# A change to a kernel

A Trainium2 kernel in raw Bass. Each change is traced through the code before it is run; then its result is given, and at the end why.

## The inputs

From the reference program:

~~~python
kernel_name = 'mk_conv_attn_hybrid_d2_conv_nchw512_r2_15d6fb'
~~~

The reference program's inputs, by name, type and shape:

~~~text
x: float32 [4, 256, 32, 32]
L0_conv_Wq: float32 [32, 256]
L0_conv_bq: float32 [32]
L0_conv_Wk: float32 [32, 256]
L0_conv_bk: float32 [32]
L0_conv_Wv: float32 [256, 256]
L0_conv_bv: float32 [256]
L0_conv_alpha: float32 [1]
L1_attn_proxy: float32 [16, 256]
L1_ffn_gate_w: float32 [8, 256]
L1_ffn_w1: float32 [8, 256, 1024]
L1_ffn_b1: float32 [8, 1024]
L1_ffn_w2: float32 [8, 1024, 256]
L1_ffn_b2: float32 [8, 256]
~~~

## The kernel

This version passes the check below. Parts that the changes do not touch are left out, as marked.

~~~python
from contextlib import ExitStack
import concourse.bass as bass
from concourse import mybir
from concourse.alu_op_type import AluOpType as ALU
F32 = mybir.dt.float32
F32R = mybir.dt.float32r
BF16 = mybir.dt.bfloat16
I32 = mybir.dt.int32
U32 = mybir.dt.uint32
ACT = mybir.ActivationFunctionType
AX = mybir.AxisListType
P = 128
B, C, N = 4, 256, 1024
KT = C // P
IT = N // P
NT = B * IT
TOK = B * N
MID = 32
HALF = 512
NP = 16
E, F = 8, 1024
EXT = NP + E
CW = C + EXT
VW = CW + EXT
XW = C + E
EARLY = 2
# ... lines 27 to 35 stand in the diff
W2AT = 2 * KT * F
# ... lines 37 to 40 left out
def wait_apart(eng, sem, value):
    eng.wait_ge(sem, value)
    eng.nop(nofuse=True)
def mm3(eng, out, lhs, rhs, first, last):
    (lh, ll), (rh, rl) = lhs, rhs
    eng.matmul(out, ll, rh, start=first, stop=False)
    eng.matmul(out, lh, rl, start=False, stop=False)
    return eng.matmul(out, lh, rh, start=False, stop=last)
# ... lines 49 to 52 left out
class Tokens:
    def __init__(self, keep, sem):
# ... lines 55 to 59 left out
        self.top, self.total = keep("tok_top", [P, NT]), keep("tok_total", [P, NT])
# ... lines 61 to 64 left out
    def mean_var(self, dve, lo, hi, n, last_part=True):
# ... lines 66 to 114 left out
    def whole_weights(self, pool, lo, hi, n):
        weights = self.weights[:, lo:hi, :]
        pool.wait_ge(self.total_d, n * 2 + 2)
        pool.tensor_tensor(weights, weights, self.total[:, lo:hi].unsqueeze(2).to_broadcast([P, hi - lo, NP]),
                           ALU.mult).then_inc(self.weights_d, 1)
# ... lines 120 to 125 left out
def build(nc, x_ch, x_tok, wqk3, bqk3, wv_t, wv, bv, bv_t, alpha, proxy_t, gate_t, w1, b1_t, w2, b2, out):
    wsplit = nc.dram_tensor("wsplit", [E, P, WROW], F32, kind="Internal").ap()
    normed = nc.dram_tensor("normed", [TOK + PAD, XW], F32, kind="Internal").ap()
    with ExitStack() as outer:
        def sem(name):
            return outer.enter_context(nc.semaphore(name))
        def keep(name, shape, dt=F32):
            return outer.enter_context(nc.sbuf_tensor(name, shape, dt))
        tok = Tokens(keep, sem)
        wbuf = keep("wbuf", [P, 2, WROW], F32R)
        ident = keep("ident", [P, P])
        fixed = Fixed(keep)
        raw = keep("raw", [P, 2 * B * XW])
        xraw = raw[:, 0:KT * N].rearrange("p (k n) -> p k n", k=KT)
        xn = raw[:, :].rearrange("p (q b d) -> p q b d", q=2, b=B)
        stage_a(nc, sem, tok, wbuf, ident, fixed, xraw, wsplit, normed, proxy_t, gate_t,
                x_ch, x_tok, wqk3, bqk3, wv_t, wv, bv, bv_t, alpha, w1, w2)
# ... lines 143 to 150 stand in the diff
        def sb(name, shape, dt=F32):
            return ctx.enter_context(nc.sbuf_tensor(name, shape, dt))
        xh, xl = sb("xh", [P, KT, N], F32R), sb("xl", [P, KT, N], F32R)
        wqh, wql = sb("wqh", [P, 2, KT, 3 * MID], F32R), sb("wql", [P, 2, KT, 3 * MID], F32R)
# ... lines 155 to 162 left out
        bv_col, ones, bv_wide = prob[:, 0, 0:KT], prob[:, 0, P:2 * P], prob[:, 1, 0:KT * P].rearrange("p (k n) -> p k n", k=KT)
# ... lines 164 to 199 left out
        def _(sp):
# ... lines 201 to 217 left out
            def store(i, par, part):
                at = slice(part * W2AT, (part + 1) * W2AT)
# ... lines 220 to 479 left out
        def _(pe):
# ... lines 481 to 499 left out
            def project_qk(b, kind):
# ... lines 501 to 506 left out
                for n in range(N // HALF):
                    cols = slice(n * HALF, (n + 1) * HALF)
# ... lines 509 to 512 left out
            def image(b, more):
                pe.wait_ge(pt_ok, done(b * IT - 1))
                def project_v(ch):
# ... lines 516 to 519 left out
                    for j in range(2):
                        dst = ps_pt[1][:, j * HALF:j * HALF + VW] if ch % 2 == 0 else ps_o[:, j, 0:VW]
                        rows = slice((2 * ch + j) * P, (2 * ch + j + 1) * P)
# ... lines 523 to 526 left out
                def score(it):
# ... lines 528 to 530 left out
                    for n in range(N // HALF):
                        cols = slice(n * HALF, (n + 1) * HALF)
# ... lines 533 to 567 left out
            project_qk(0, 0)
# ... lines 569 to 575 stand in the diff
        def ps(name, shape):
            return ctx.enter_context(nc.psum_tensor(name, shape, F32))
# ... lines 578 to 584 stand in the diff
        prod_in, weight_in = sb("prod_in", [P, B, 2 * NP]), sb("weight_in", [P, B, 2 * NP])
# ... lines 586 to 594 left out
        top, top_id = sb("top", [P, B, 8]), sb("top_id", [P, B, 8], U32)
# ... lines 596 to 602 left out
        place_f, place_i = sb("place_f", [P, KB]), sb("place_i", [P, KB], I32)
        spot_i, spot = sb("spot_i", [P, 2, KB], I32), sb("spot", [P, 2, KB])
        gap, gap_exp, gap_den = sb("gap", [P, B]), sb("gap_exp", [P, B]), sb("gap_den", [P, B])
        share, hot_share = sb("share", [P, 2, B]), sb("hot_share", [P, 2, B, E])
# ... lines 607 to 617 stand in the diff
        ps_rank = ps_turn[:, 2 * P:2 * P + B * E]
        ps_count = ps_a[:, 0:E]
        def sems(names):
            return [sem("b_" + n) for n in names.split()]
        const0, routing_set, zeroed, second_in, biases_in = sems("const0 routing_set zeroed second_in biases_in")
        prep_d, turn_in, turn_mm, turned_d, x1_d = sems("prepared turn_in turn_mm turned x_normed")
        a_mm, state_mm, out_mm, rank_mm, rec_mm = sems("a_mm state_mm out_mm rank_mm rec_mm")
        attn_d, state_d, tok_d, stat2_d, mv2_d, raw_d, mg_d = sems("attn state tok stats2 mean_var2 raw_logit mean_gate")
        logit_d, top_d, gap_d, topid_d, topf_d, hot_d, chose_d, rank_d = sems(
            "logit top gap top_id top_f hot chose rank")
        var2_d, inv2_d, shift2_d, gap2_d, gexp_d, den_d, w1_d, w2_d, hs_d, combined = sems(
            "var2 inv_std2 shift2 gap2 gap_exp gap_den share1 share2 hot_share combined")
        newly_d, count_d, hotrank_d, placef_d, placei_d, spoti_d, spot_d = sems(
            "newly count hot_rank place_f place_i spot_i spot")
        lane_d, lane_tile_d, lane_part_d, tile_d, cell_d = sems("lane lane_tile lane_part tile_no cell")
        x2_d, tok_out = sems("x2 tok_out")
        x2_out = sems("x2_out0 x2_out1")
        counted, table_step, decode_step = sems("counted table_step decode_step")
# ... lines 636 to 638 left out
        def middle_and_end(eng, body):
# ... lines 640 to 642 left out
            for i in range(CH - 2, CH + 2):
                body(i, i % 2)
        block = ctx.enter_context(nc.Block())
        out_v = out[0:TOK, :].rearrange("(b c p) d -> c p b d", b=B, p=P)
        normed_v = normed[0:TOK, :].rearrange("(b c p) d -> c p b d", b=B, p=P)
        @block.sync
        def _(sp):
            sp.dma_start(wbuf[:, 1, 0:W2AT].bitcast(F32), wsplit[0, :, 0:W2AT]).then_inc(second_in, 16)
            sp.dma_start(bias1[:, :, :], b1_t).then_inc(biases_in, 16)
            sp.dma_start(bias2[:, :, :].rearrange("p e c -> p (e c)"),
                         b2.rearrange("e c -> (e c)").partition_broadcast(P)).then_inc(biases_in, 16)
            def body(i, par):
                if exists(i - 1):
                    wait_apart(sp, combined, done(i - 1))
                    wait_apart(sp, x2_d, done(i - 1))
                    sp.dma_start(normed_v[bass.ds(i - 1, 1)].rearrange("a p b d -> p (a b) d"), x2[:, 1 - par]).then_inc(x2_out[1 - par], 16)
                if exists(i):
                    wait_apart(sp, tok_d, done(i))
                    sp.dma_start(out_v[bass.ds(i, 1)].rearrange("a p b d -> p (a b) d"),
                                 chunk_tiles(tok, i)).then_inc(tok_out, 16)
            for i in range(0, 2):
                body(i, i % 2)
            middle_and_end(sp, body)
            sp.wait_ge(tok_out, 16 * CH)
            for s in x2_out:
                sp.wait_ge(s, 8 * CH)
            sp.wait_ge(biases_in, 32)
            sp.wait_ge(second_in, 16)
        @block.gpsimd
        def _(pool):
            for s in (prep_d, turn_in, var2_d, inv2_d, shift2_d, gap2_d, w2_d, hs_d, combined, newly_d, count_d, tile_d):
                pool.sem_inc(s, CREDIT)
            def prepare(c, par):
# ... lines 676 to 690 left out
                pool.tensor_copy(inv_shift[:, par], tok.inv_shift[:, :, :].rearrange("p s (b c) -> p s b c", b=B)[
                    :, :, :, bass.ds(c, 1)].rearrange("p s b a -> p s (b a)")).then_inc(prep_d, 1)
# ... lines 693 to 718 left out
            def normalise(c):
# ... lines 720 to 722 left out
                pool.tensor_tensor(inv2[:, :], mv2[:, :, 1], fixed.eps[:, :].to_broadcast([P, B]), ALU.add).then_inc(var2_d, 1)
                pool.wait_ge(var2_d, done(c))
                pool.tensor_tensor(inv2[:, :], inv2[:, :], fixed.minus_half[:, :].to_broadcast([P, B]), ALU.pow).then_inc(inv2_d, 1)
                pool.wait_ge(inv2_d, done(c))
                pool.tensor_tensor(shift2[:, :], shift2[:, :], inv2[:, :], ALU.mult).then_inc(shift2_d, 1)
            def body(i, par):
                if exists(i - 1):
                    relative_gap(i - 1)
                if exists(i + 2):
                    prepare(i + 2, par)
                if exists(i - 1):
                    combine(i - 1, 1 - par)
                    count(i - 1, 1 - par)
                if exists(i):
                    normalise(i)
                if exists(i - 1):
                    next_tile(i - 1)
# ... lines 740 to 742 left out
            body(-2, 0)
            pool.wait_ge(zeroed, 4)
# ... lines 745 to 757 stand in the diff
                pool.iota(dst, pattern=pattern, base=base, channel_multiplier=channel, allow_small_or_imprecise_dtypes=True)
            pool.iota(records[:, CELLS:COLS], pattern=[[0, (COLS - CELLS) // 2], [P, 2]], base=TOK, channel_multiplier=1
# ... lines 760 to 769 left out
        def _(act):
# ... lines 771 to 788 left out
            def evacuate_turned(c, par):
# ... lines 790 to 792 left out
                for b in range(B):
                    rows = slice(b * 2 * NP, b * 2 * NP + NP)
# ... lines 795 to 806 left out
            def body(i, par):
                if exists(i - 1):
                    act.wait_ge(gap2_d, done(i - 1))
                    act.activation(gap_exp[:, :], gap[:, :], ACT.Exp).then_inc(gexp_d, 1)
                if exists(i + 2):
                    first_norm(i + 2, par)
                if exists(i - 1):
                    second_norm(i - 1, 1 - par)
                if exists(i + 2):
                    evacuate_turned(i + 2, par)
                if exists(i - 1):
                    number_lanes(i - 1, 1 - par)
# ... lines 819 to 828 left out
        def _(dve):
# ... lines 830 to 915 left out
            def mark(c, par):
# ... lines 917 to 919 left out
                for k in range(2):
                    last = dve.tensor_tensor(hot[:, par, k], expert_id[:, :].unsqueeze(1).to_broadcast([P, B, E]),
# ... lines 922 to 925 left out
            def body(i, par):
# ... lines 927 to 956 left out
            def make_table():
                n = 0
                def then(instruction):
                    nonlocal n
                    n += 1
# ... lines 962 to 995 stand in the diff
                    dve.wait_ge(decode_step, n)
                dve.wait_ge(rec_mm, done(CH - 1))
                then(dve.scalar_tensor_tensor(out=empty[:, :], in0=ps_rec[:, 0:CELLS], scalar=0.0, in1=padding_id[:, :],
                                              op0=ALU.is_equal, op1=ALU.mult), 1)
# ... lines 1000 to 1019 left out
        def _(pe):
# ... lines 1021 to 1030 left out
            def attend(c, par):
# ... lines 1032 to 1038 left out
                for b in range(B):
                    at = b * STRIDE - b * 2 * NP
# ... lines 1041 to 1073 left out
            def body(i, par):
                if exists(i):
                    output(i, par)
                if exists(i - 1):
                    rank_choices(i - 1, 1 - par)
                if isinstance(i, int) and i == CH + 1:
                    pe.wait_ge(count_d, done(CH - 1))
                    pe.wait_ge(attn_d, done(CH - 1))
                    pe.matmul(ps_count, ones[:, :], counts_m[:, :], start=True, stop=True).then_inc(counted, 1)
                if exists(i + 1):
                    attend(i + 1, 1 - par)
                if exists(i + 2):
                    turn(i + 2)
                if exists(i - 2):
                    record(i - 2, par)
            for i in range(-2, 2):
# ... lines 1090 to 1093 left out
                    pe.wait_ge(routing_set, 2)
# ... lines 1095 to 1101 stand in the diff
        def ps(name, shape):
            return ctx.enter_context(nc.psum_tensor(name, shape, F32))
        SLOT, LEAD = 4, 3
        BANKS = FT // 2
        from_row, to_row = sb("from_row", [P, SLOT, 2], I32), sb("to_row", [P, 2, 2], I32)
        x = sb("x_rows", [P, SLOT, 2, XW])
        share = sb("x_share", [P, SLOT, 2])
        xth, xtl = sb("xth", [P, 2, KT, PAIR], F32R), sb("xtl", [P, 2, KT, PAIR], F32R)
        g = sb("g", [P, FT, PAIR])
        gh, gl = sb("gh", [P, 2, FT, PAIR], F32R), sb("gl", [P, 2, FT, PAIR], F32R)
        yb, y = sb("yb", [P, 2, C]), sb("y", [P, 2, 2, C])
        ps_h = ps("ps_h", [P, BANKS, 2, PAIR])
        ps_x = ps("ps_x", [P, KT, PAIR])
        ps_y = [ps(f"ps_y{i}", [P, 2, C]) for i in range(2)]
        w1_in, w2_in = [sem(f"c_w1_in{par}") for par in range(2)], sem("c_w2_in")
        x_in = [sem(f"c_x_in{i}") for i in range(SLOT)]
# ... lines 1118 to 1123 stand in the diff
            return u * BANKS + (q + 1 + CREDIT * BANKS)
        def halves(u, s):
            return u * 2 + (s + 1 + CREDIT * 2)
        def steps(eng, body, lo, hi, end):
# ... lines 1128 to 1160 stand in the diff
                sp.dma_start(wbuf[:, slot % 2, 0:W2AT].bitcast(F32),
                             wsplit[bass.ds(e, 1)].rearrange("a p w -> (a p) w")[:, 0:W2AT],
                             cond=changed).then_inc(w1_in[slot % 2], 16)
            def second_layer(t):
                first, nxt = entry(sp, T_FIRST, t, 1), entry(sp, T_NEXT, t, E - 1)
                buffer = entry(sp, T_BUFFER, t, 1)
                wait_apart(sp, y_mm, done(t - 1))
                if later(t, 1):
                    wait_apart(sp, w2_in, t * 16)
# ... lines 1170 to 1195 stand in the diff
                pool.tensor_copy(from_row[:, slot, :], records[:, bass.ds(column, 2)]).then_inc(from_d, 1)
                if later(u, SLOT):
                    wait_apart(pool, xt_mm, done(u - SLOT))
                    wait_apart(pool, share_d, done(u - SLOT))
                wait_apart(pool, from_d, done(u))
                for s in range(2):
# ... lines 1202 to 1208 stand in the diff
                pool.tensor_copy(to_row[:, par, :], records[:, bass.ds(column, 2)]).then_inc(to_d, 1)
                wait_apart(pool, y_d, done(u))
                wait_apart(pool, to_d, done(u))
                for s in range(2):
# ... lines 1213 to 1225 stand in the diff
        @block.scalar
# ... lines 1227 to 1253 stand in the diff
        def _(dve):
            for s in (xl_d, yb_d, y_d, share_d):
# ... lines 1256 to 1303 stand in the diff
        def _(pe):
            for s in (xt_mm, y_mm):
                pe.sem_inc(s, CREDIT)
            pe.sem_inc(h_mm, CREDIT * BANKS)
# ... lines 1308 to 1342 stand in the diff
                            pe.wait_ge(gl_d, halves(u, f // (FT // 2)))
                        last = mm3(pe, ps_y[par][:, s, :], (gh[:, par, f, rows], gl[:, par, f, rows]), (wh[:, f], wl[:, f]),
# ... lines 1345 to 1360 stand in the diff
def kernel(x, L0_conv_Wq, L0_conv_bq, L0_conv_Wk, L0_conv_bk, L0_conv_Wv, L0_conv_bv, L0_conv_alpha,
# ... lines 1362 to 1365 left out
    flat = np.asarray(x).reshape(B, C, N)
# ... lines 1367 to 1394 left out
~~~

## The check

Each version is built for the chip and then run in the instruction-level simulator with its race detector on. The run must end, and the outputs must be finite and agree with the reference within bounds. A version can fail by a data race, a semaphore race, a deadlock, NaN or inf, wrong values, a read of memory that it has not written, or a refusal by the build. The simulator fills memory that was never written with NaN and refuses most reads of bytes that still belong to an earlier tile. The race detector takes semaphore waits and drains, with what follows from them, as order. Queue order serves between TensorE's matmuls and transposes, except in the row-tile case below; on another engine it does not order a compute instruction's write after an earlier compute instruction's read, whatever the distance. It also counts as data races, when nothing orders them, two engines on one PSUM bank and 32-partition quadrant, reads included; two matmuls from different row tiles of one tiling mode into one bank and quadrant; and two Pool instructions in which different Q7 cores both read or both write the same 16 partitions, the cores being counted from each operand's start partition. A wait on an engine's compute instruction covers its earlier compute instructions. Most reads of SBUF or PSUM bytes last written under another tensor's name are refused, padding included.

## Change 1, to the kernel above

~~~diff
--- before.py
+++ after.py
@@ -27,9 +27,15 @@
 FT = F // P
 CAP = TOK
 PAIR = 2 * P
-PAIRS = 2 * TOK // PAIR + E - 1
-USUAL = 2 * TOK // PAIR + E // 2
-COLS = (E * CAP + E * PAIR) // P
+PERIOD = 8
+LONE = PERIOD - 1
+LONES = E // 2
+FULL = 2 * TOK // PAIR
+USUAL = FULL + LONES
+FULL_TOP = FULL + E - 2
+PAIRS = FULL_TOP + E
+REST = FULL_TOP + LONES
+COLS = (E * CAP + (E + E // 2) * PAIR) // P
 CELLS = E * CAP // P
 PAD = PAIR
 WROW = 2 * KT * F + 2 * FT * C
@@ -143,8 +149,14 @@
         tabs = keep("tabs", [P, 7, PAIRS], I32)
         bias1, bias2 = keep("bias1", [P, E, FT]), keep("bias2", [P, E, C])
         records = keep("records", [P, COLS], I32)
-        stage_b(nc, sem, tok, wbuf, wsplit, ident, fixed, xn, tabs, bias1, bias2, records, normed, b1_t, b2, out)
-        stage_c(nc, sem, wbuf, ident, tabs, bias1, bias2, records, wsplit, normed, out)
+        count_i, n_pairs = keep("count_i", [P, E], I32), keep("n_pairs", [P, E])
+        ends = keep("ends", [P, E])
+        pair_experts = keep("pair_experts", [P, PAIRS])
+        expert_id = keep("expert_id", [P, E])
+        stage_b(nc, sem, tok, wbuf, wsplit, ident, fixed, xn, tabs, bias1, bias2, records, count_i, n_pairs, ends,
+                pair_experts, expert_id, normed, b1_t, b2, out)
+        stage_c(nc, sem, wbuf, ident, tabs, bias1, bias2, records, count_i, n_pairs, ends, pair_experts, expert_id,
+                wsplit, normed, out)
 def stage_a(nc, sem, tok, wbuf, ident, fixed, xraw, wsplit, normed, proxy_t, gate_t,
             x_ch, x_tok, wqk3, bqk3, wv_t, wv, bv, bv_t, alpha, w1, w2):
     with ExitStack() as ctx:
@@ -569,7 +581,8 @@
             project_qk(0, 1)
             pe.wait_ge(wsm_ok, 2)
             images(pe, image)
-def stage_b(nc, sem, tok, wbuf, wsplit, ident, fixed, xn, tabs, bias1, bias2, records, normed, b1_t, b2, out):
+def stage_b(nc, sem, tok, wbuf, wsplit, ident, fixed, xn, tabs, bias1, bias2, records, count_i, n_pairs, ends,
+            expert, expert_id, normed, b1_t, b2, out):
     with ExitStack() as ctx:
         def sb(name, shape, dt=F32):
             return ctx.enter_context(nc.sbuf_tensor(name, shape, dt))
@@ -578,7 +591,7 @@
         KB = 2 * B
         STRIDE = P + 2 * NP
         causal, before, ones = sb("causal", [P, P]), sb("before", [P, P], BF16), sb("ones", [P, P], BF16)
-        expert_id, place0, tile_id = sb("expert_id", [P, E]), sb("place0", [P, E]), sb("tile_id", [P, PAIRS])
+        place0, tile_id = sb("place0", [P, E]), sb("tile_id", [P, REST])
         lane_id, column_id = sb("lane_id", [P, P], BF16), sb("column_id", [P, CELLS], BF16)
         part_id, tile_no = sb("part_id", [P, 1]), sb("tile_no", [P, B])
         padding_id, nothing = sb("padding_id", [P, CELLS]), sb("nothing", [P, CELLS], BF16)
@@ -607,11 +620,10 @@
         lane, lane_tile = sb("lane", [P, KB, P], BF16), sb("lane_tile", [P, 2, KB, P], BF16)
         lane_part, cell = sb("lane_part", [P, 2, KB, P], BF16), sb("cell", [P, 2, KB, CELLS], BF16)
         empty = sb("empty", [P, CELLS])
-        count_i, tiles_i = sb("count_i", [P, E], I32), sb("tiles_i", [P, E], I32)
-        n_tiles, ends = sb("n_tiles", [P, E]), sb("ends", [P, E])
-        past, picked = sb("past", [P, PAIRS, E]), sb("picked", [P, PAIRS, E])
-        passed, starts, first = sb("passed", [P, PAIRS]), sb("starts", [P, PAIRS]), sb("first", [P, PAIRS])
-        expert, expert_i = sb("expert", [P, PAIRS]), sb("expert_i", [P, PAIRS], I32)
+        pairs_i = sb("pairs_i", [P, E], I32)
+        past, picked = sb("past", [P, REST, E]), sb("picked", [P, REST, E])
+        passed, starts, first = sb("passed", [P, REST]), sb("starts", [P, REST]), sb("first", [P, REST])
+        expert_i = sb("expert_i", [P, REST], I32)
         ps_out = ps("ps_out", [P, B, HALF])
         ps_a, ps_state = ps("ps_a", [P, HALF]), ps("ps_state", [P, HALF])
         ps_turn, ps_rec = ps("ps_turn", [P, HALF]), ps("ps_rec", [P, HALF])
@@ -745,13 +757,17 @@
             pool.memset(causal[:, :], 1.0).then_inc(const0, 1)
             pool.memset(before[:, :], 1.0).then_inc(const0, 1)
             pool.memset(ones[:, :], 1.0)
+            by_period = tile_id[:, 0:LONES * PERIOD].rearrange("p (a b) -> p a b", b=PERIOD)
             pool.wait_ge(const0, 3)
             pool.affine_select(out=causal[:, :], in_=causal[:, :], compare_op=ALU.is_ge, fill=0.0, base=0,
                                pattern=[[1, P]], channel_multiplier=-1).then_inc(routing_set, 1)
             pool.affine_select(out=before[:, :], in_=before[:, :], compare_op=ALU.is_gt, fill=0.0, base=0,
                                pattern=[[1, P]], channel_multiplier=-1)
             for dst, pattern, base, channel in (
-                    (expert_id[:, :], [[1, E]], 0, 0), (place0[:, :], [[CAP, E]], 0, 0), (tile_id[:, :], [[1, PAIRS]], 0, 0),
+                    (expert_id[:, :], [[1, E]], 0, 0), (place0[:, :], [[CAP, E]], 0, 0),
+                    (by_period[:, :, 0:LONE], [[LONE, LONES], [1, LONE]], 0, 0),
+                    (by_period[:, :, LONE], [[LONE, LONES]], LONE - 1, 0),
+                    (tile_id[:, LONES * PERIOD:REST], [[1, REST - LONES * PERIOD]], LONES * LONE, 0),
                     (lane_id[:, :], [[1, P]], 0, 0), (column_id[:, :], [[1, CELLS]], 0, 0), (part_id[:, :], [[0, 1]], 0, 1),
                     (tile_no[:, :], [[IT * P, B]], P, 0),
                     (padding_id[:, :], [[0, CELLS // 2], [P, 2]], TOK + P, 1)):
@@ -962,34 +978,33 @@
                     instruction.then_inc(table_step, 1)
                     dve.wait_ge(table_step, n)
                 def per_pair(x):
-                    return x.unsqueeze(1).to_broadcast([P, PAIRS, E])
+                    return x.unsqueeze(1).to_broadcast([P, REST, E])
                 dve.wait_ge(counted, 1)
-                then(dve.tensor_scalar(count_i[:, :], ps_count, float(PAIR - 1), None, ALU.add))
-                then(dve.tensor_scalar(tiles_i[:, :], count_i[:, :], PAIR.bit_length() - 1, None, ALU.arith_shift_right))
-                then(dve.tensor_scalar(n_tiles[:, :], tiles_i[:, :], 1.0, None, ALU.max))
-                then(dve.tensor_tensor_scan(ends[:, :], ones[:, 0:E], n_tiles[:, :], 0.0, ALU.mult, ALU.add))
-                dve.tensor_copy(tabs[:, T_TOTAL, 0:1], ends[:, E - 1:E])
-                then(dve.tensor_tensor(past[:, :, :], tile_id[:, :].unsqueeze(2).to_broadcast([P, PAIRS, E]),
+                then(dve.tensor_scalar(count_i[:, :], ps_count, float(P - 1), None, ALU.add))
+                then(dve.tensor_scalar(pairs_i[:, :], count_i[:, :], PAIR.bit_length() - 1, None, ALU.arith_shift_right))
+                then(dve.tensor_scalar(n_pairs[:, :], pairs_i[:, :], 1.0, None, ALU.max))
+                then(dve.tensor_tensor_scan(ends[:, :], ones[:, 0:E], n_pairs[:, :], 0.0, ALU.mult, ALU.add))
+                then(dve.tensor_tensor(past[:, :, :], tile_id[:, :].unsqueeze(2).to_broadcast([P, REST, E]),
                                        per_pair(ends[:, :]), ALU.is_ge))
                 then(dve.tensor_reduce(passed[:, :], past[:, :, :], AX.X, ALU.add))
-                then(dve.tensor_tensor(picked[:, :, :], past[:, :, :], per_pair(n_tiles[:, :]), ALU.mult))
+                then(dve.tensor_tensor(picked[:, :, :], past[:, :, :], per_pair(n_pairs[:, :]), ALU.mult))
                 then(dve.tensor_reduce(starts[:, :], picked[:, :, :], AX.X, ALU.add))
                 then(dve.tensor_tensor(starts[:, :], tile_id[:, :], starts[:, :], ALU.subtract))
                 then(dve.tensor_scalar(starts[:, :], starts[:, :], float(PAIR // P), None, ALU.mult))
-                then(dve.scalar_tensor_tensor(out=tabs[:, T_COLUMN, :], in0=passed[:, :], scalar=float(CAP // P),
+                then(dve.scalar_tensor_tensor(out=tabs[:, T_COLUMN, 0:REST], in0=passed[:, :], scalar=float(CAP // P),
                                               in1=starts[:, :], op0=ALU.mult, op1=ALU.add))
-                then(dve.tensor_scalar(expert[:, :], passed[:, :], float(E - 1), None, ALU.min))
-                dve.tensor_copy(tabs[:, T_EXPERT, :], expert[:, :])
-                dve.tensor_scalar(tabs[:, T_NEXT, :], expert[:, :], 1.0, float(E - 1), ALU.add, ALU.min)
+                then(dve.tensor_scalar(expert[:, 0:REST], passed[:, :], float(E - 1), None, ALU.min))
+                dve.tensor_copy(tabs[:, T_EXPERT, 0:REST], expert[:, 0:REST])
+                dve.tensor_scalar(tabs[:, T_NEXT, 0:REST], expert[:, 0:REST], 1.0, float(E - 1), ALU.add, ALU.min)
                 dve.memset(tabs[:, T_FIRST, 0:1], 0)
-                dve.tensor_tensor(first[:, 1:PAIRS], expert[:, 1:PAIRS], expert[:, 0:PAIRS - 1], ALU.is_gt)
+                dve.tensor_tensor(first[:, 1:REST], expert[:, 1:REST], expert[:, 0:REST - 1], ALU.is_gt)
                 dve.memset(tabs[:, T_CHANGED, 0:1], 0)
                 dve.tensor_scalar(tabs[:, T_CHANGED, 1:2], expert[:, 1:2], 0.0, None, ALU.is_gt)
-                dve.tensor_tensor(tabs[:, T_CHANGED, 2:PAIRS], expert[:, 2:PAIRS], expert[:, 0:PAIRS - 2], ALU.is_gt)
-                then(dve.tensor_copy(expert_i[:, :], expert[:, :]))
-                dve.tensor_scalar(tabs[:, T_BUFFER, :], expert_i[:, :], 1, None, ALU.bitwise_and)
-                then(dve.scalar_tensor_tensor(out=tabs[:, T_FIRST, 1:PAIRS], in0=expert[:, 1:PAIRS], scalar=float(E - 1),
-                                              in1=first[:, 1:PAIRS], op0=ALU.is_lt, op1=ALU.mult))
+                dve.tensor_tensor(tabs[:, T_CHANGED, 2:REST], expert[:, 2:REST], expert[:, 0:REST - 2], ALU.is_gt)
+                then(dve.tensor_copy(expert_i[:, :], expert[:, 0:REST]))
+                dve.tensor_scalar(tabs[:, T_BUFFER, 0:REST], expert_i[:, :], 1, None, ALU.bitwise_and)
+                then(dve.scalar_tensor_tensor(out=tabs[:, T_FIRST, 1:REST], in0=expert[:, 1:REST], scalar=float(E - 1),
+                                              in1=first[:, 1:REST], op0=ALU.is_lt, op1=ALU.mult))
             def decode():
                 def then(instruction, n):
                     instruction.then_inc(decode_step, 1)
@@ -1095,7 +1110,8 @@
                 body(i, i % 2)
             middle_and_end(pe, body)
 T_EXPERT, T_COLUMN, T_FIRST, T_NEXT, T_BUFFER, T_TOTAL, T_CHANGED = range(7)
-def stage_c(nc, sem, wbuf, ident, tabs, bias1, bias2, records, wsplit, normed, out):
+def stage_c(nc, sem, wbuf, ident, tabs, bias1, bias2, records, count_i, n_pairs, ends, pair_experts, expert_id,
+            wsplit, normed, out):
     with ExitStack() as ctx:
         def sb(name, shape, dt=F32):
             return ctx.enter_context(nc.sbuf_tensor(name, shape, dt))
@@ -1118,6 +1134,14 @@
         y_out, from_d, to_d = sem("c_y_out"), sem("c_from_row"), sem("c_to_row")
         xt_mm, h_mm, y_mm = sem("c_xt_mm"), sem("c_h_mm"), sem("c_y_mm")
         share_d = sem("c_share")
+        lone_w = sb("lone_w", [P, WROW], F32R)
+        lone_in = [sem(f"c_lone_w{i + 1}_in") for i in range(2)]
+        lone_set, lone_step = sem("c_lone_table"), sem("c_lone_steps")
+        lone_tiles_i, lone_tiles = sb("lone_tiles_i", [P, E], I32), sb("lone_tiles", [P, E])
+        lone_ends, lone_column = sb("lone_ends", [P, E]), sb("lone_column", [P, E])
+        lone_past, lone_hit = sb("lone_past", [P, E, E]), sb("lone_hit", [P, E, E])
+        lone_expert, lone_at = sb("lone_expert", [P, E]), sb("lone_at", [P, E])
+        lone_total, buffer_f = sb("lone_total", [P, 2]), sb("buffer_f", [P, PAIRS - USUAL + 1])
         xh_d, xl_d, g_d = sem("c_x_high"), sem("c_x_low"), sem("c_g")
         gh_d, gl_d, yb_d, y_d = (sem("c_" + n) for n in ("g_high", "g_low", "yb", "y"))
         def banks(u, q):
@@ -1128,33 +1152,40 @@
             u = lo
             if hi == USUAL:
                 start = lo + SLOT
-                loops = (hi - LEAD - start) // SLOT
+                loops = (hi - LEAD - start) // PERIOD
                 for u in range(lo, start):
-                    body(u, u % SLOT)
+                    body(u, u % PERIOD)
                 with eng.Fori(0, loops) as k:
-                    for i in range(SLOT):
-                        body(k * SLOT + (start + i), (start + i) % SLOT)
-                u = start + loops * SLOT
+                    for i in range(PERIOD):
+                        body(k * PERIOD + (start + i), (start + i) % PERIOD)
+                u = start + loops * PERIOD
             for u in range(u, end + 1):
-                body(u, u % SLOT)
+                body(u, u % PERIOD)
         def within(u, lo, hi):
             return not isinstance(u, int) or lo <= u < hi
         def all_pairs(eng, run):
             run(0, USUAL)
             with eng.If(entry(eng, T_TOTAL, 0, PAIRS) > USUAL):
                 run(USUAL, PAIRS)
+        def alone(u, at):
+            return at % PERIOD == LONE and not (isinstance(u, int) and u >= USUAL)
+        def rows_of(u, at):
+            return P if alone(u, at) else PAIR
+        def periods(u, at):
+            return u // PERIOD if isinstance(u, int) else (u - at % PERIOD) // PERIOD
         def later(u, step):
             return not isinstance(u, int) or u >= step
         def entry(eng, row, u, top):
             return eng.value_load(tabs[0:1, row, bass.ds(u, 1)], min_val=0, max_val=top)
-        def before(u, slot):
-            return u // SLOT if isinstance(u, int) else (u - slot) // SLOT
-        def loads_of_first_layer(u, slot):
-            return before(u, slot) * (SLOT // 2) + (slot + 1) // 2
+        def before(u, at):
+            return u // SLOT if isinstance(u, int) else (u - at % SLOT) // SLOT
+        def loads_of_first_layer(u, at):
+            return before(u, at) * (SLOT // 2) + (at % SLOT + 1) // 2
         block = ctx.enter_context(nc.Block())
         @block.sync
         def _(sp):
-            def first_layer(u, slot):
+            def first_layer(u, at):
+                slot = at % SLOT
                 changed, e = entry(sp, T_CHANGED, u, 1), entry(sp, T_EXPERT, u, E - 1)
                 if later(u, 2):
                     wait_apart(sp, h_mm, banks(u - 2, BANKS - 1))
@@ -1170,26 +1201,42 @@
                 sp.dma_start(wbuf[:, bass.ds(1 - buffer, 1), W2AT:WROW].rearrange("p a w -> p (a w)").bitcast(F32),
                              wsplit[bass.ds(nxt, 1)].rearrange("a p w -> (a p) w")[:, W2AT:WROW],
                              cond=first).then_inc(w2_in, 16)
+            def lone_weights(u, at):
+                layer, n = at // 2, W2AT // 2
+                e = entry(sp, T_EXPERT, u + (LONE - at), E - 1)
+                cols = slice(at * n, (at + 1) * n)
+                sp.dma_start(lone_w[:, cols].bitcast(F32),
+                             wsplit[bass.ds(e, 1)].rearrange("a p w -> (a p) w")[:, cols]).then_inc(lone_in[layer], 16)
             def run(lo, hi):
-                def body(u, slot):
+                def body(u, at):
                     if within(u + 2, max(lo, 1), hi):
-                        first_layer(u + 2, (slot + 2) % SLOT)
+                        first_layer(u + 2, at + 2)
                     if within(u, max(lo - 1, 0), hi - 1):
                         second_layer(u)
+                    if at < 4 and not (isinstance(u, int) and u + LONE - at >= USUAL):
+                        lone_weights(u, at)
                 for u in range(max(lo, 1), lo + 2):
-                    first_layer(u, u % SLOT)
+                    first_layer(u, u % PERIOD)
                 if lo:
                     second_layer(lo - 1)
+                else:
+                    wait_apart(sp, lone_set, 1)
                 steps(sp, body, lo, hi, hi)
                 for par in range(2):
                     sp.wait_ge(w1_in[par], 16 * ((hi - 1 + par) // 2))
                 sp.wait_ge(w2_in, (hi - 1) * 16)
+                if lo == 0:
+                    for s in lone_in:
+                        sp.wait_ge(s, LONES * 32)
             all_pairs(sp, run)
         @block.gpsimd
         def _(pool):
             for s in (from_d, to_d):
                 pool.sem_inc(s, CREDIT)
-            def gather(u, slot):
+            def gather(u, at):
+                slot = at % SLOT
+                if at == LONE and isinstance(u, int) and u == LONE:
+                    wait_apart(pool, lone_set, 1)
                 column = entry(pool, T_COLUMN, u, COLS - 2)
                 if later(u, SLOT):
                     wait_apart(pool, x_in[slot], before(u, slot) * 32)
@@ -1202,7 +1249,8 @@
                     pool.indirect_dma_start(out=x[:, slot, s, :], out_offset=None, in_=normed,
                                             in_offset=bass.IndirectOffsetOnAxis(ap=from_row[:, slot, s:s + 1], axis=0)
                                             ).then_inc(x_in[slot], 16)
-            def scatter(u, par):
+            def scatter(u, at):
+                par = at % 2
                 column = entry(pool, T_COLUMN, u, COLS - 2)
                 if later(u, 1):
                     wait_apart(pool, y_out, u * 32)
@@ -1213,13 +1261,13 @@
                     pool.indirect_dma_start(out=out, out_offset=bass.IndirectOffsetOnAxis(ap=to_row[:, par, s:s + 1], axis=0),
                                             in_=y[:, par, s, :], in_offset=None, compute_op=ALU.add).then_inc(y_out, 16)
             def run(lo, hi):
-                def body(u, slot):
+                def body(u, at):
                     if within(u + LEAD, lo, hi):
-                        gather(u + LEAD, (slot + LEAD) % SLOT)
+                        gather(u + LEAD, at + LEAD)
                     if within(u - 2, lo, hi):
-                        scatter(u - 2, slot % 2)
+                        scatter(u - 2, at)
                 for u in range(lo, min(lo + LEAD, hi)):
-                    gather(u, u % SLOT)
+                    gather(u, u % PERIOD)
                 steps(pool, body, lo, hi, hi + 1)
                 pool.wait_ge(y_out, hi * 32)
             all_pairs(pool, run)
@@ -1227,27 +1275,29 @@
         def _(act):
             act.sem_inc(xh_d, CREDIT)
             act.sem_inc(g_d, CREDIT * BANKS)
-            def x_high(u, par):
+            def x_high(u, at):
+                par, n = at % 2, rows_of(u, at)
                 act.wait_ge(xt_mm, done(u))
                 act.wait_ge(h_mm, banks(u - 2, BANKS - 1))
-                act.activation(xth[:, par], ps_x[:, :, :], ACT.Copy).then_inc(xh_d, 1)
-            def hidden(u):
+                act.activation(xth[:, par, :, 0:n], ps_x[:, :, 0:n], ACT.Copy).then_inc(xh_d, 1)
+            def hidden(u, at):
+                n = rows_of(u, at)
                 e = entry(act, T_EXPERT, u, E - 1)
                 for q in range(BANKS):
                     act.wait_ge(h_mm, banks(u, q))
                     if q % 2 == 0:
                         act.wait_ge(gl_d, halves(u - 1, q // 2))
                     for f in (2 * q, 2 * q + 1):
-                        last = act.activation(g[:, f, :], ps_h[:, q, f % 2, :], ACT.Gelu_apprx_tanh,
+                        last = act.activation(g[:, f, 0:n], ps_h[:, q, f % 2, 0:n], ACT.Gelu_apprx_tanh,
                                               bias=bias1[:, bass.ds(e, 1), f:f + 1].rearrange("p a f -> p (a f)"))
                     last.then_inc(g_d, 1)
             def run(lo, hi):
-                def body(u, slot):
+                def body(u, at):
                     if within(u, lo, hi):
-                        hidden(u)
+                        hidden(u, at)
                     if within(u + 1, lo, hi):
-                        x_high(u + 1, 1 - slot % 2)
-                x_high(lo, lo % 2)
+                        x_high(u + 1, at + 1)
+                x_high(lo, lo % PERIOD)
                 steps(act, body, lo, hi, hi - 1)
             all_pairs(act, run)
         @block.vector
@@ -1256,48 +1306,109 @@
                 dve.sem_inc(s, CREDIT)
             for s in (gh_d, gl_d):
                 dve.sem_inc(s, CREDIT * 2)
-            def x_low(u, slot):
-                par = slot % 2
+            def lone_table():
+                step = 0
+                def then(instruction):
+                    nonlocal step
+                    step += 1
+                    instruction.then_inc(lone_step, 1)
+                    dve.wait_ge(lone_step, step)
+                def by_expert(x):
+                    return x.unsqueeze(1).to_broadcast([P, E, E])
+                def by_lone(x):
+                    return x.unsqueeze(2).to_broadcast([P, E, E])
+                def in_periods(x):
+                    return x[:, 0:LONES * PERIOD].rearrange("p (a b) -> p a b", b=PERIOD)
+                extra = USUAL - LONES * PERIOD
+                dve.tensor_tensor(in_periods(tabs[:, T_CHANGED, :])[:, 1:LONES, 1], in_periods(pair_experts[:, :])[:, 1:LONES, 1],
+                                  in_periods(pair_experts[:, :])[:, 0:LONES - 1, LONE - 2], ALU.is_gt)
+                dve.tensor_tensor(tabs[:, T_CHANGED, LONES * PERIOD + 1:LONES * PERIOD + 2],
+                                  pair_experts[:, LONES * PERIOD + 1:LONES * PERIOD + 2],
+                                  pair_experts[:, LONES * PERIOD - 3:LONES * PERIOD - 2], ALU.is_gt)
+                dve.memset(in_periods(tabs[:, T_CHANGED, :])[:, :, LONE], 0)
+                dve.memset(tabs[:, T_CHANGED, USUAL:PAIRS], 1)
+                dve.memset(tabs[:, T_FIRST, USUAL - 1:PAIRS], 1)
+                then(dve.tensor_scalar(lone_tiles_i[:, :], count_i[:, :], P.bit_length() - 1, None, ALU.arith_shift_right))
+                then(dve.tensor_copy(lone_tiles[:, :], lone_tiles_i[:, :]))
+                then(dve.scalar_tensor_tensor(out=lone_tiles[:, :], in0=n_pairs[:, :], scalar=float(-(PAIR // P)),
+                                              in1=lone_tiles[:, :], op0=ALU.mult, op1=ALU.add))
+                then(dve.tensor_scalar(lone_tiles[:, :], lone_tiles[:, :], 0.0, None, ALU.max))
+                dve.tensor_scalar(lone_at[:, :], n_pairs[:, :], float(PAIR // P), None, ALU.mult)
+                dve.memset(lone_hit[:, 0, :], 1.0).then_inc(lone_step, 1)
+                step += 1
+                dve.wait_ge(lone_step, step)
+                then(dve.tensor_tensor_scan(lone_ends[:, :], lone_hit[:, 0, :], lone_tiles[:, :], 0.0, ALU.mult, ALU.add))
+                dve.scalar_tensor_tensor(out=lone_at[:, :], in0=expert_id[:, :], scalar=float(CAP // P), in1=lone_at[:, :],
+                                         op0=ALU.mult, op1=ALU.add)
+                dve.tensor_scalar(lone_total[:, 0:1], ends[:, E - 1:E], float(-FULL), 0.0, ALU.add, ALU.max)
+                then(dve.tensor_scalar(lone_total[:, 1:2], lone_ends[:, E - 1:E], float(-LONES), 0.0, ALU.add, ALU.max))
+                dve.scalar_tensor_tensor(out=tabs[:, T_TOTAL, 0:1], in0=lone_total[:, 0:1], scalar=float(USUAL),
+                                         in1=lone_total[:, 1:2], op0=ALU.add, op1=ALU.add)
+                then(dve.tensor_tensor(lone_past[:, :, :], by_lone(expert_id[:, :]), by_expert(lone_ends[:, :]), ALU.is_ge))
+                then(dve.tensor_reduce(lone_expert[:, :], lone_past[:, :, :], AX.X, ALU.add))
+                then(dve.tensor_tensor(lone_hit[:, :, :], by_expert(expert_id[:, :]), by_lone(lone_expert[:, :]), ALU.is_equal))
+                then(dve.tensor_tensor(lone_hit[:, :, :], lone_hit[:, :, :], by_expert(lone_at[:, :]), ALU.mult))
+                then(dve.tensor_reduce(lone_column[:, :], lone_hit[:, :, :], AX.X, ALU.add))
+                then(dve.tensor_scalar(lone_at[:, :], lone_expert[:, :], float(E), float(COLS - 2), ALU.is_equal, ALU.mult))
+                then(dve.tensor_tensor(lone_column[:, :], lone_column[:, :], lone_at[:, :], ALU.add))
+                then(dve.tensor_scalar(pair_experts[:, REST:PAIRS], lone_expert[:, LONES:E], float(E - 1), None, ALU.min))
+                dve.tensor_scalar(in_periods(tabs[:, T_EXPERT, :])[:, :, LONE], lone_expert[:, 0:LONES], float(E - 1), None, ALU.min)
+                dve.tensor_copy(tabs[:, T_EXPERT, REST:PAIRS], pair_experts[:, REST:PAIRS])
+                dve.tensor_copy(in_periods(tabs[:, T_COLUMN, :])[:, :, LONE], lone_column[:, 0:LONES])
+                dve.tensor_copy(tabs[:, T_COLUMN, REST:PAIRS], lone_column[:, LONES:E])
+                dve.tensor_copy(tabs[:, T_NEXT, USUAL - 1:PAIRS - 1], pair_experts[:, USUAL:PAIRS])
+                then(dve.tensor_copy(buffer_f[:, 0:1], tabs[:, T_BUFFER, USUAL - 1:USUAL]))
+                for i in range(1, PAIRS - USUAL + 1):
+                    then(dve.tensor_scalar(buffer_f[:, i:i + 1], buffer_f[:, i - 1:i], -1.0, 1.0, ALU.mult, ALU.add))
+                dve.tensor_copy(tabs[:, T_BUFFER, USUAL:PAIRS], buffer_f[:, 1:PAIRS - USUAL + 1]).then_inc(lone_set, 1)
+            def x_low(u, at):
+                par, n = at % 2, rows_of(u, at)
                 dve.wait_ge(xh_d, done(u))
-                dve.tensor_tensor(xtl[:, par], ps_x[:, :, :], xth[:, par].bitcast(F32), ALU.subtract).then_inc(xl_d, 1)
-            def keep_share(u, slot):
+                dve.tensor_tensor(xtl[:, par, :, 0:n], ps_x[:, :, 0:n], xth[:, par, :, 0:n].bitcast(F32), ALU.subtract
+                                  ).then_inc(xl_d, 1)
+            def keep_share(u, at):
+                slot = at % SLOT
                 e = entry(dve, T_EXPERT, u, E - 1)
                 dve.wait_ge(x_in[slot], (before(u, slot) + 1) * 32)
                 dve.tensor_copy(share[:, slot, :], x[:, slot, :, bass.ds(C + e, 1)].rearrange("p s a -> p (s a)")).then_inc(share_d, 1)
-            def split_hidden(u, par, s):
-                at = slice(s * FT // 2, (s + 1) * FT // 2)
+            def split_hidden(u, at, s):
+                par, n = at % 2, rows_of(u, at)
+                fs = slice(s * FT // 2, (s + 1) * FT // 2)
                 dve.wait_ge(g_d, banks(u, 2 * s + 1))
                 dve.wait_ge(y_mm, done(u - 2))
-                dve.tensor_copy(gh[:, par, at], g[:, at, :]).then_inc(gh_d, 1)
+                dve.tensor_copy(gh[:, par, fs, 0:n], g[:, fs, 0:n]).then_inc(gh_d, 1)
                 dve.wait_ge(gh_d, halves(u, s))
-                dve.tensor_tensor(gl[:, par, at], g[:, at, :], gh[:, par, at].bitcast(F32), ALU.subtract).then_inc(gl_d, 1)
-            def result(u, slot):
+                dve.tensor_tensor(gl[:, par, fs, 0:n], g[:, fs, 0:n], gh[:, par, fs, 0:n].bitcast(F32), ALU.subtract
+                                  ).then_inc(gl_d, 1)
+            def result(u, at):
+                slot, m = at % SLOT, rows_of(u, at) // P
                 e, par = entry(dve, T_EXPERT, u, E - 1), slot % 2
                 dve.wait_ge(y_mm, done(u))
                 dve.wait_ge(y_d, done(u - 1))
-                dve.tensor_tensor(yb[:, :, :], ps_y[par][:, :, :], bias2[:, bass.ds(e, 1), :].to_broadcast([P, 2, C]),
+                dve.tensor_tensor(yb[:, 0:m, :], ps_y[par][:, 0:m, :], bias2[:, bass.ds(e, 1), :].to_broadcast([P, m, C]),
                                   ALU.add).then_inc(yb_d, 1)
                 if later(u, 2):
                     dve.wait_ge(y_out, (u - 1) * 32)
                 dve.wait_ge(yb_d, done(u))
                 dve.wait_ge(share_d, done(u))
-                for s in range(2):
+                for s in range(m):
                     last = dve.tensor_scalar(y[:, par, s, :], yb[:, s, :], share[:, slot, s:s + 1], None, ALU.mult)
                 last.then_inc(y_d, 1)
             def run(lo, hi):
-                def body(u, slot):
-                    par = slot % 2
+                def body(u, at):
                     if within(u - 2, lo, hi):
-                        result(u - 2, (slot + 2) % SLOT)
+                        result(u - 2, at + PERIOD - 2)
                     if within(u, lo, hi):
-                        split_hidden(u, par, 0)
+                        split_hidden(u, at, 0)
                     if within(u + 1, lo, hi):
-                        x_low(u + 1, (slot + 1) % SLOT)
-                        keep_share(u + 1, (slot + 1) % SLOT)
+                        x_low(u + 1, at + 1)
+                        keep_share(u + 1, at + 1)
                     if within(u, lo, hi):
-                        split_hidden(u, par, 1)
-                x_low(lo, lo % SLOT)
-                keep_share(lo, lo % SLOT)
+                        split_hidden(u, at, 1)
+                if lo == 0:
+                    lone_table()
+                x_low(lo, lo % PERIOD)
+                keep_share(lo, lo % PERIOD)
                 steps(dve, body, lo, hi, hi + 1)
             all_pairs(dve, run)
         @block.tensor
@@ -1308,35 +1419,44 @@
             def unread():
                 for _ in range(14):
                     pe.matmul(ps_y[0][:, 0, 0:P], ident[:, :], ident[:, :], start=True, stop=True)
-            def turn_x(u, slot):
+            def turn_x(u, at):
+                slot = at % SLOT
                 pe.wait_ge(x_in[slot], (before(u, slot) + 1) * 32)
                 pe.wait_ge(xl_d, done(u - 1))
-                for s in range(2):
+                for s in range(rows_of(u, at) // P):
                     for k in range(KT):
                         last = pe.transpose(ps_x[:, k, s * P:(s + 1) * P], x[:, slot, s, k * P:(k + 1) * P], ident[:, :])
                 last.then_inc(xt_mm, 1)
-            def layer1(u, slot):
-                par = slot % 2
-                wh, wl = [wbuf[:, par, i * W2AT // 2:(i + 1) * W2AT // 2].rearrange("p (k n) -> p k n", k=KT) for i in range(2)]
+            def layer1(u, at):
+                par, n = at % 2, rows_of(u, at)
+                both = lone_w[:, 0:W2AT] if alone(u, at) else wbuf[:, par, 0:W2AT]
+                wh, wl = [both[:, i * W2AT // 2:(i + 1) * W2AT // 2].rearrange("p (k n) -> p k n", k=KT) for i in range(2)]
                 if later(u, 1):
-                    pe.wait_ge(w1_in[par], loads_of_first_layer(u, slot) * 16)
+                    pe.wait_ge(w1_in[par], loads_of_first_layer(u, at) * 16)
+                if alone(u, at):
+                    pe.wait_ge(lone_in[0], periods(u, at) * 32 + 32)
                 pe.wait_ge(xl_d, done(u))
                 for q in range(BANKS):
                     pe.wait_ge(g_d, banks(u - 1, q))
                     for f in (2 * q, 2 * q + 1):
                         rows = slice(f * P, (f + 1) * P)
                         for k in range(KT):
-                            last = mm3(pe, ps_h[:, q, f % 2, :], (wh[:, k, rows], wl[:, k, rows]),
-                                       (xth[:, par, k], xtl[:, par, k]), k == 0, k == KT - 1)
+                            last = mm3(pe, ps_h[:, q, f % 2, 0:n], (wh[:, k, rows], wl[:, k, rows]),
+                                       (xth[:, par, k, 0:n], xtl[:, par, k, 0:n]), k == 0, k == KT - 1)
                     last.then_inc(h_mm, 1)
-            def layer2(u, par):
-                buffer = entry(pe, T_BUFFER, u, 1)
-                both = wbuf[:, bass.ds(buffer, 1), W2AT:WROW].rearrange("p a w -> p (a w)")
+            def layer2(u, at):
+                par = at % 2
+                if alone(u, at):
+                    both = lone_w[:, W2AT:WROW]
+                    pe.wait_ge(lone_in[1], periods(u, at) * 32 + 32)
+                else:
+                    buffer = entry(pe, T_BUFFER, u, 1)
+                    both = wbuf[:, bass.ds(buffer, 1), W2AT:WROW].rearrange("p a w -> p (a w)")
                 wh, wl = [both[:, i * W2AT // 2:(i + 1) * W2AT // 2].rearrange("p (f n) -> p f n", f=FT) for i in range(2)]
                 if later(u, 1):
                     pe.wait_ge(w2_in, u * 16)
                 pe.wait_ge(yb_d, done(u - 2))
-                for s in range(2):
+                for s in range(rows_of(u, at) // P):
                     rows = slice(s * P, (s + 1) * P)
                     for f in range(FT):
                         if s == 0 and f % (FT // 2) == 0:
@@ -1345,16 +1465,16 @@
                                    f == 0, f == FT - 1)
                 last.then_inc(y_mm, 1)
             def run(lo, hi):
-                def body(u, slot):
+                def body(u, at):
                     if within(u, lo, hi):
-                        layer1(u, slot)
+                        layer1(u, at)
                     if within(u + 1, lo, hi):
-                        turn_x(u + 1, (slot + 1) % SLOT)
+                        turn_x(u + 1, at + 1)
                     if within(u - 1, lo, hi):
-                        layer2(u - 1, 1 - slot % 2)
+                        layer2(u - 1, at + PERIOD - 1)
                 if lo == 0:
                     unread()
-                turn_x(lo, lo % SLOT)
+                turn_x(lo, lo % PERIOD)
                 steps(pe, body, lo, hi, hi)
             all_pairs(pe, run)
 INPUTS = ["x_ch", "x_tok", "wqk3", "bqk3", "wv_t", "wv", "bv", "bv_t", "alpha", "proxy_t", "gate_t", "w1", "b1_t", "w2", "b2"]
~~~

### Trace

1. The diff, in order.
   - Constants: PERIOD, LONE, LONES, FULL, USUAL, FULL_TOP, PAIRS, REST, COLS.
   - Outer scope: `count_i`, `n_pairs`, `ends`, `pair_experts`, `expert_id` move to `keep`.
   - Stage B: `tile_id` is REST wide with a period layout from three iotas; the table covers `0:REST`; the T_TOTAL write leaves.
   - Stage C, shared: `lone_w`, lone tables, four semaphores; loops step by PERIOD; `alone`, `rows_of`, `periods`.
   - SP: `lone_weights` and a wait on `lone_set`. Pool: a conditional wait. ACT, DVE, PE: narrower operands for lone tiles. DVE: `lone_table`.

2. Constants. FULL = 8192/256 = 32, LONES = 4, USUAL = 36, FULL_TOP = 38, PAIRS = 46, REST = 42, COLS = (32768 + 12·256)/128 = 280, CELLS = 256. In `tile_id`, entries 0..6 get 0..6, entry 7 repeats 6, entry 8 gets 7, and 32..41 get 28..37. These are all 38 full pairs, and the three iotas fill 42 entries. Two experts can hold 4096 each, giving 32 + 6 = 38 pairs, so FULL_TOP holds.

3. Does a column leave `records`? The pair sum is at least (8192 − 8·128)/256 = 28, so a spare entry reaches 256 + 2·(37 − 28) = 274. A dummy lone gets 278, the bound `COLS - 2`. Both read two columns inside 280, filled by the iota over `CELLS:COLS`. In range.

4. Lone counts. `count_i` is c + 127. Shifted by 7 it is ceil(c/128); shifted by 8 it is the number of pairs. Tiles minus twice the pairs, clamped at 0, is 0 or 1. For c = 300: 3 tiles, 1 pair, 1 lone, at column 32e + 2. Its second column holds no token of e. Counts agree.

5. Does `lone_table` race on DVE? Each dependent step sits behind `then`, and the memset of `lone_hit[:, 0, :]` increments by hand with `step += 1`, so that wait also covers `lone_at`. The writes of T_EXPERT and T_TOTAL are followed by `then(dve.tensor_copy(buffer_f[:, 0:1], ...))`, whose wait covers them before DVE's own `entry`. The T_CHANGED repairs compare 9, 17, 25 with 5, 13, 21, and 33 with 29, the previous loads of the odd buffer. Lone slots get 0. Ordered.

6. Pool's wait reads `if at == LONE and isinstance(u, int) and u == LONE`. Ints run for u = 0..3, so gathers 0..6 are static. Gather 7 comes in the Fori at u = 4, where the index is no int, so the wait is never emitted. Is T_COLUMN entry 7 then read early? Gather 4, in body 1, already ran `wait_apart(pool, share_d, done(u - SLOT))` for pair 0. That increment comes from `keep_share(0)`, behind `lone_table` on DVE, and a wait covers earlier instructions of that engine. Closed by share_d.

7. Other readers. SP reads only entry 1 of T_CHANGED and T_EXPERT before `wait_apart(sp, lone_set, 1)`, bytes `lone_table` does not write. ACT reaches entry 7 after `x_high(7)` waits for xt_mm, which needs xl_d, again behind `lone_table`. PE has the same chain. Safe.

8. Lone weights. SP at u = 0..3 sends quarters of 2048 columns: at 0, 1 to `lone_in[0]`, at 2, 3 to `lone_in[1]`. The loop runs (36 − 3 − 4)//8 = 3 trips, u = 4..27, loading for 15, 23, 31. The tail 32..35 would target 39 and is skipped. Each semaphore gets 4·32, matching `LONES * 32`. PE waits for 32, 64, 96, 128.

9. Are the weights overwritten while read? At u = 8, `first_layer(10)` waits h_mm for pair 8, past layer 1 of 7. `second_layer(8)` waits y_mm done(7), past layer 2 of 7. Both precede `lone_weights(8, 0)` on SP, and no later period's increments can meet the earlier wait. Closed.

10. Stale halves. A lone writes 128 columns of ps_x, xth, g and gh, and each reader takes `0:n` or one s. `scatter(7)` still sends `y[:, 1, 1]`, written by pair 5, through the empty second column. `result(9)` waits `y_out` at 8·32 before rewriting it. No unwritten read appears.

11. The extra run 36..45. w2_in stands at 35·16 after the first run; `second_layer(35)` follows with T_FIRST 35 forced to 1 and T_NEXT 35 = `pair_experts` 36. T_BUFFER alternates from entry 35. The T_TOTAL ceiling is 36 + 6 + 4 = 46. Consistent.

12. Space, since `lone_w` adds 32 KiB. Outer tensors in bytes per partition: wbuf 65536, ident 512, raw 2·4·264·4 = 8448, tabs 1288, biases 8448, records 1120, moved tables 312. Together 85664.

13. Tokens is also built with `keep`. Its tile declaration is left out. However, `chunk_tiles(tok, i)` feeds an fp32 store of [P, B, C] for every chunk, with `tok_out` waited only at the end and no parity index. No input DMA for those tiles stands in stage B's SP body. All 32 tiles of 256 fp32 values therefore appear resident: 32768. With top, total and weights (2304), the outer part is at least 120736.

14. Stage C: x 8448, xth and xtl 8192, g 8192, gh and gl 32768, yb and y 6144, small rows 80, together 63824. New: lone_w 32768 and the lone tables 756. The stage takes 97348, so the total is at least 218084. The Trainium skill's SBUF page gives 224 KiB active, less 16 KiB of descriptor scratch, about 208 KiB = 212992. The excess is about 5092 bytes, before the omitted tensors. Without the new buffers the sum is 184560, which fits.

15. Within 5 KiB of the limit, the sum deserves a second look. Nothing in it is freed before stage C, because `raw`, `wbuf` and `tok` belong to `outer`. Gathers on Pool need the descriptor scratch. Omitted lines can only raise the figure, unless the token tiles are held otherwise.

16. Weighing. Synchronisation and indices close; the boldest access is the Pool's read of entry 7, ordered by share_d. The fault met first would be allocation, before any instruction runs, with stage C about 5 KiB above usable space. The token-tile term is inferred, so doubt remains. The forecast is a refusal by the build.

Verdict before the run: the build refuses it (chance of passing: 40 in 100).

### Result

The version was refused by the build.

~~~text
AssertionError: ran out of SBUF while allocating tensor lone_w (dt.float32r[128, 8192]); need 32768B, have 22656B (base=206688, top=229344)
  line 1512, in kernel: build(nc, *args, out)
  line 158, in build: stage_c(nc, sem, wbuf, ident, tabs, bias1, bias2, records, count_i, n_pairs, ends, pair_experts, expert_id,
  line 1137, in stage_c: lone_w = sb("lone_w", [P, WROW], F32R)
  line 1117, in sb: return ctx.enter_context(nc.sbuf_tensor(name, shape, dt))
~~~

## Trying a fix

Step 14 found this overflow. At `lone_w`, 32768 bytes are needed and 22656 are free, so 10112 are missing, with 756 more for the lone tables below it. Stage C can take `x_rows` from the idle `raw` and keep one copy of `xth` and `xtl`.

~~~diff
--- before.py
+++ after.py
@@ -156,5 +156,5 @@
         stage_b(nc, sem, tok, wbuf, wsplit, ident, fixed, xn, tabs, bias1, bias2, records, count_i, n_pairs, ends,
                 pair_experts, expert_id, normed, b1_t, b2, out)
-        stage_c(nc, sem, wbuf, ident, tabs, bias1, bias2, records, count_i, n_pairs, ends, pair_experts, expert_id,
+        stage_c(nc, sem, wbuf, ident, raw, tabs, bias1, bias2, records, count_i, n_pairs, ends, pair_experts, expert_id,
                 wsplit, normed, out)
 def stage_a(nc, sem, tok, wbuf, ident, fixed, xraw, wsplit, normed, proxy_t, gate_t,
@@ -1111,5 +1111,5 @@
             middle_and_end(pe, body)
 T_EXPERT, T_COLUMN, T_FIRST, T_NEXT, T_BUFFER, T_TOTAL, T_CHANGED = range(7)
-def stage_c(nc, sem, wbuf, ident, tabs, bias1, bias2, records, count_i, n_pairs, ends, pair_experts, expert_id,
+def stage_c(nc, sem, wbuf, ident, raw, tabs, bias1, bias2, records, count_i, n_pairs, ends, pair_experts, expert_id,
             wsplit, normed, out):
     with ExitStack() as ctx:
@@ -1121,7 +1121,7 @@
         BANKS = FT // 2
         from_row, to_row = sb("from_row", [P, SLOT, 2], I32), sb("to_row", [P, 2, 2], I32)
-        x = sb("x_rows", [P, SLOT, 2, XW])
+        x = raw[:, :].rearrange("p (i s d) -> p i s d", i=SLOT, s=2)
         share = sb("x_share", [P, SLOT, 2])
-        xth, xtl = sb("xth", [P, 2, KT, PAIR], F32R), sb("xtl", [P, 2, KT, PAIR], F32R)
+        xth, xtl = sb("xth", [P, KT, PAIR], F32R), sb("xtl", [P, KT, PAIR], F32R)
         g = sb("g", [P, FT, PAIR])
         gh, gl = sb("gh", [P, 2, FT, PAIR], F32R), sb("gl", [P, 2, FT, PAIR], F32R)
@@ -1277,8 +1277,8 @@
             act.sem_inc(g_d, CREDIT * BANKS)
             def x_high(u, at):
-                par, n = at % 2, rows_of(u, at)
+                n = rows_of(u, at)
                 act.wait_ge(xt_mm, done(u))
-                act.wait_ge(h_mm, banks(u - 2, BANKS - 1))
-                act.activation(xth[:, par, :, 0:n], ps_x[:, :, 0:n], ACT.Copy).then_inc(xh_d, 1)
+                act.wait_ge(h_mm, banks(u - 1, BANKS - 1))
+                act.activation(xth[:, :, 0:n], ps_x[:, :, 0:n], ACT.Copy).then_inc(xh_d, 1)
             def hidden(u, at):
                 n = rows_of(u, at)
@@ -1363,7 +1363,7 @@
                 dve.tensor_copy(tabs[:, T_BUFFER, USUAL:PAIRS], buffer_f[:, 1:PAIRS - USUAL + 1]).then_inc(lone_set, 1)
             def x_low(u, at):
-                par, n = at % 2, rows_of(u, at)
+                n = rows_of(u, at)
                 dve.wait_ge(xh_d, done(u))
-                dve.tensor_tensor(xtl[:, par, :, 0:n], ps_x[:, :, 0:n], xth[:, par, :, 0:n].bitcast(F32), ALU.subtract
+                dve.tensor_tensor(xtl[:, :, 0:n], ps_x[:, :, 0:n], xth[:, :, 0:n].bitcast(F32), ALU.subtract
                                   ).then_inc(xl_d, 1)
             def keep_share(u, at):
@@ -1443,5 +1443,5 @@
                         for k in range(KT):
                             last = mm3(pe, ps_h[:, q, f % 2, 0:n], (wh[:, k, rows], wl[:, k, rows]),
-                                       (xth[:, par, k, 0:n], xtl[:, par, k, 0:n]), k == 0, k == KT - 1)
+                                       (xth[:, k, 0:n], xtl[:, k, 0:n]), k == 0, k == KT - 1)
                     last.then_inc(h_mm, 1)
             def layer2(u, at):
~~~

The patch frees 8448 + 4096 = 12544 bytes, leaving 2432 after `lone_w` for the 756 bytes of lone tables. Rewriting `xth` and `xtl` follows `h_mm` of the previous pair, which `hidden` already awaits, and `turn_x` awaits `xl_d` before it. `raw` crosses the same block boundary as the other shared tensors. The new risks are a left-out use of `raw` that is still in flight and a runtime fault in the lone tables, never yet run. Chance of passing: 77 in 100.

The patched version produced NaN or inf.

~~~text
NonfiniteError: wsplit has 262144 nan elements, 100%
~~~

### A second try, on top of the first

The allocation now passes; a fault it hid shows. The message counts 262144 NaN elements of `wsplit`, 100% of what was read. That is P · 2048, one quarter taken by `lone_weights`. In the first run the table never fetches second layers below expert 2: `T_FIRST` of entry 0 is 0, and a later first pair fetches e + 1 with e at least 1. Experts 0 and 1 are served from `wbuf`, so stage A likely never stores those halves (its loops are left out). The new `lone_weights` loads can ask for any expert. A repair must put both halves into `wsplit` before them. Stage C's SP is the place: both halves are resident there, since PE reads them without waiting for any load of them.

~~~diff
--- before.py
+++ after.py
@@ -1138,4 +1138,5 @@
         lone_in = [sem(f"c_lone_w{i + 1}_in") for i in range(2)]
         lone_set, lone_step = sem("c_lone_table"), sem("c_lone_steps")
+        early_kept = sem("c_early_kept")
         lone_tiles_i, lone_tiles = sb("lone_tiles_i", [P, E], I32), sb("lone_tiles", [P, E])
         lone_ends, lone_column = sb("lone_ends", [P, E]), sb("lone_column", [P, E])
@@ -1221,4 +1222,7 @@
                     second_layer(lo - 1)
                 else:
+                    for i in range(EARLY):
+                        sp.dma_start(wsplit[i, :, W2AT:WROW], wbuf[:, i, W2AT:WROW].bitcast(F32)).then_inc(early_kept, 16)
+                    wait_apart(sp, early_kept, EARLY * 16)
                     wait_apart(sp, lone_set, 1)
                 steps(sp, body, lo, hi, hi)
~~~

SP writes the second layers of experts 0 and 1 to `wsplit` and waits for all 32 counts before any lone load, and before `second_layer` may replace either half of `wbuf`. The concurrent first-layer load of pair 1 uses other columns. One more semaphore is taken and no SBUF. The risk is that the NaN quarter belongs to another left-out part, or that a later fault in the lone tiles still waits. Chance of passing: 83 in 100.

The patched version passed the check.

The run confirms both repairs on its data; the patched version was not run on a chip. The patch cures both faults for the check. It gives up the second copy of `xth` and `xtl`, and SP waits for two stores before its lone loads. That stage A skips these halves was a guess.

## Why change 1 failed

The first rule is the allocator's: a tensor must fit between base and top beside everything still live. The `keep` tensors of `build` and stage C's own tiles all are. Before the change, stage C held its weights in `wbuf` alone, and that protected the space. `raw` can serve again because its stage B use is over at the block boundary, and its 2112 fp32 values are exactly those of `x`.

The second rule is the check's: a load from DRAM may bring in only bytes that something has stored there. Before the change, `T_FIRST` and `T_NEXT` kept second-layer loads at expert 2 and above, so it did not matter what those halves of `wsplit` held for experts 0 and 1. `lone_weights` takes its expert from `T_EXPERT` of the lone entry, with no such limit. Storing both resident halves before the first lone load restores the condition. The passing run bears this out; stage A's own stores are not printed.

On a chip. The build refuses this version, so no program exists and nothing reaches a chip.

The trace in hindsight. The forecast of a refusal was right, and steps 12 to 14 decided it. Step 14's "about 5092 bytes" is too low: the shortage is 10112 at `lone_w`, or about 10900 with the lone tables. Step 16 repeats it with "about 5 KiB above usable space". The ceiling of 212992 has the 16 KiB of descriptor scratch taken off, while the message's top of 229344 has not. The printed base exceeds the trace's 184560 by 22128, made of left-out tensors or reserved space that the message does not itemise.

The trace missed the second fault. Steps 8 and 9 count and order the lone loads but do not ask whether `wsplit` holds what they fetch, and step 10's "No unwritten read appears" is false. Step 16 places the boldest access at the Pool's read of entry 7, while the first run that got past the build failed on a read of `wsplit`.

To carry over. When a change adds a resident buffer of tens of KiB, sum everything live at that line, outer-scope tensors included, and treat any left-out declarations as uncertain: here the printed base lay 22128 bytes above the trace's sum, reserved space included. When it adds a load from a DRAM tensor, check that every index it can take was stored, not only that the load is ordered.
